# A change to a kernel

A Trainium2 kernel in Tile for eight cores. Each change is traced through the code before it is run; then its result is given, and at the end why.

## The inputs

From the reference program:

~~~python
kernel_name = 'mk_audio_tower_d1_tok_audfeat512_r4_466a31'
~~~

The reference program's inputs, by name, type and shape, before any split over the cores:

~~~text
x: bfloat16 [8, 750, 128]
L0_tok_W1: bfloat16 [128, 512]
L0_tok_b1: bfloat16 [512]
L0_tok_W2: bfloat16 [512, 512]
L0_tok_b2: bfloat16 [512]
L0_tok_W3: bfloat16 [512, 1]
L0_tok_b3: bfloat16 [1]
L0_attn_norm_w: bfloat16 [1, 1, 128]
L0_attn_w_qkv: bfloat16 [128, 1536]
L0_attn_mem_kv: bfloat16 [2, 8, 64, 8]
L0_attn_w_out: bfloat16 [512, 128]
L0_attn_b_out: bfloat16 [128]
L0_attn_out_norm_w: bfloat16 [1, 1, 128]
L0_ffn_switch_w: bfloat16 [16, 128]
L0_ffn_switch_b: bfloat16 [16]
L0_ffn_expert_w: bfloat16 [16, 128, 128]
L0_ffn_expert_b: bfloat16 [16, 128]
~~~

## The kernel

This version passes the check below.

~~~python
import numpy as np
import ml_dtypes
import concourse.bass as bass
import concourse.tile as tile
from concourse import mybir
from concourse.libnrt import PhysicalAddress, get_dma_mask_from_physical, logical_to_physical_core_id
F32 = mybir.dt.float32
BF16 = mybir.dt.bfloat16
AF = mybir.ActivationFunctionType
OP = mybir.AluOpType
AX = mybir.AxisListType
T, C, H, G, E = 750, 128, 512, 375, 16
NJ, NI, P = 6, 3, 125
CAP = 225.0
LN2 = float(np.log(2.0))
ALL = ("core_a", "core_b", "hbm")
ENG = 8
PIECES = ((0, 20), (20, 55), (55, 90), (90, 125))
def _to_rank0(arm):
    dst = logical_to_physical_core_id(arm.logical - arm.logical % 8, arm.node_id_4, trn_type="TRN2")
    free = get_dma_mask_from_physical(arm.pa.phys, dst)
    engines = [e for e in range(16) if free >> e & 1][-ENG:]
    assert len(engines) == ENG and dst // 8 == arm.pa.phys // 8
    return PhysicalAddress.from_phys(dst), sum(1 << e for e in engines)
def input_shard_spec():
    return {"x": (ALL, None, None)}
def _consts():
    bf = ml_dtypes.bfloat16
    k = np.arange(128)
    ident = np.eye(128)
    tstrict = (k[:, None] < k[None, :]).astype(np.float64)
    tincl = (k[:, None] <= k[None, :]).astype(np.float64)
    e8t = np.stack([(2 * m + k[:, None] // 64 == np.arange(8)[None, :]) for m in range(4)], axis=1).reshape(128, 32)
    e8 = np.zeros((128, 512))
    e8[0:8] = np.arange(512)[None, :] // 64 == np.arange(8)[:, None]
    ones = np.ones((128, 128))
    rev = np.broadcast_to(np.concatenate([15.0 - np.arange(E), 3.0 - np.arange(E) // 4]), (128, 2 * E))
    cb = np.concatenate([tstrict, tincl, ones, ones / 128.0, e8t, e8, rev, -ident], axis=1).astype(bf)
    r = np.arange(8)
    before = (r[None, :, None] < r[:, None, None]) * np.ones((1, 1, 128))
    return ident.astype(bf), cb, before.astype(np.float32).reshape(64, 128)
def kernel(tc, ins, outs):
    nc = tc.nc
    x = ins["x"]
    out = outs[0]
    idn, cbn, befn = _consts()
    id_d = nc.inline_tensor(idn, name="cid")
    cb_d = nc.inline_tensor(cbn, name="cbf")
    bef_d = nc.inline_tensor(befn, name="cbef")
    ET = mybir.EngineType
    order = {ET.PE, ET.Activation, ET.DVE, ET.SP}
    with tc.sbuf_pool(name="const", bufs=1) as cp, tc.sbuf_pool(name="work", bufs=1) as wp, tc.manual_schedule(engines=order):
        def sb(shape, dt, name):
            return wp.tile(shape, dt, name=name)
        nc.scalar.preload_act_table_set("gelu_and_others")
        xs = cp.tile([P, NJ, C], BF16, name="xs")
        nc.sync.dma_start(out=xs[:], in_=x[0].rearrange("(p j) c -> p j c", j=NJ))
        identt = cp.tile([128, 128], BF16, name="identt")
        nc.scalar.dma_start(out=identt[:], in_=id_d[:])
        ident = identt[:]
        w1 = cp.tile([C, H], BF16, name="w1")
        nc.sync.dma_start(out=w1[:], in_=ins["L0_tok_W1"][:])
        b1r = cp.tile([4, 128], BF16, name="b1r")
        nc.scalar.dma_start(out=b1r[:], in_=ins["L0_tok_b1"].rearrange("(a b) -> a b", a=4))
        w2 = cp.tile([128, 4, H], BF16, name="w2")
        w2v = ins["L0_tok_W2"].rearrange("(k p) n -> p k n", p=128)
        nc.sync.dma_start(out=w2[:, 0:2], in_=w2v[:, 0:2])
        smA = cp.tile([8, 128], BF16, name="smA")
        nc.scalar.dma_start(out=smA[0:4], in_=ins["L0_tok_b2"].rearrange("(a b) -> a b", a=4))
        nc.sync.dma_start(out=smA[4:8], in_=ins["L0_tok_W3"].rearrange("(a b) o -> a (b o)", a=4))
        nc.sync.dma_start(out=w2[:, 2:4], in_=w2v[:, 2:4])
        warm = sb([128, 512], BF16, "warm")
        nc.vector.memset(warm[:], 0.0)
        xsh = cp.tile([P, 1, C], BF16, name="xsh")
        nc.vector.memset(xsh[:], 0.0)
        nc.gpsimd.dma_start(out=xsh[0:P - 1], in_=x[0, NJ:].rearrange("(p j) c -> p j c", j=NJ)[:, 0:1])
        cb = cp.tile([128, cbn.shape[1]], BF16, name="cb")
        nc.sync.dma_start(out=cb[:], in_=cb_d[:])
        smB = cp.tile([17, 128], BF16, name="smB")
        nc.gpsimd.dma_start(out=smB[0:1], in_=ins["L0_attn_norm_w"][0])
        nc.gpsimd.dma_start(out=smB[1:17], in_=ins["L0_ffn_switch_w"][:])
        b3 = cp.tile([P, 1], BF16, name="b3")
        nc.gpsimd.dma_start(out=b3[:], in_=ins["L0_tok_b3"].rearrange("(a o) -> a o", a=1).broadcast_to([P, 1]))
        wqkv = cp.tile([C, 1536], BF16, name="wqkv")
        nc.sync.dma_start(out=wqkv[:], in_=ins["L0_attn_w_qkv"][:])
        mem = cp.tile([128, 2, 4, 8], BF16, name="mem")
        nc.gpsimd.dma_start(out=mem[:], in_=ins["L0_attn_mem_kv"].rearrange("t (m h) c n -> (h c) t m n", h=2))
        wout = cp.tile([128, 4, C], BF16, name="wout")
        nc.sync.dma_start(out=wout[:], in_=ins["L0_attn_w_out"].rearrange("(m p) o -> p m o", p=128))
        wob = cp.tile([P, C], BF16, name="wob")
        nc.gpsimd.dma_start(out=wob[:], in_=ins["L0_attn_out_norm_w"][0].broadcast_to([P, C]))
        bout = cp.tile([1, C], BF16, name="bout")
        nc.gpsimd.dma_start(out=bout[:], in_=ins["L0_attn_b_out"].rearrange("(a o) -> a o", a=1))
        sbias = cp.tile([1, E], BF16, name="sbias")
        nc.gpsimd.dma_start(out=sbias[:], in_=ins["L0_ffn_switch_b"].rearrange("(a o) -> a o", a=1))
        eb = cp.tile([E, C], BF16, name="eb")
        nc.gpsimd.dma_start(out=eb[:], in_=ins["L0_ffn_expert_b"][:])
        ew = cp.tile([128, E, C], BF16, name="ew")
        nc.sync.dma_start(out=ew[:], in_=ins["L0_ffn_expert_w"].rearrange("e f d -> f e d"))
        pid = nc.sync.partition_id()
        bef = cp.tile([8, 128], F32, name="bef")
        nc.sync.dma_start(out=bef[:], in_=bef_d[bass.ds(pid * 8, 8), :])
        tstr = cb[:, 0:128]
        tinc = cb[:, 128:256]
        ones = cb[:, 256:384]
        ones128 = cb[:, 384:512]
        e8t = cb[:, 512:544].rearrange("p (m h) -> p m h", m=4)
        e8 = cb[0:8, 544:1056]
        rev2 = cb[0:P, 1056:1088].rearrange("p (a e) -> p a e", a=2)
        rev = cb[0:P, 1056:1072]
        nident = cb[:, 1088:1216]
        ngv = sb([P, G], F32, "ngv")
        nc.gpsimd.iota(ngv[:], pattern=[[-1, NI], [-NI, P]], base=0, channel_multiplier=0, allow_small_or_imprecise_dtypes=True)
        tstr_f = sb([P, P], F32, "tstr_f")
        ones375_f = sb([P, P], F32, "ones375_f")
        nc.gpsimd.memset(ones375_f[:], 1.0 / 375.0)
        nc.gpsimd.tensor_copy(out=tstr_f[:], in_=tstr[0:P, 0:P])
        hb3 = sb([P, 1], F32, "hb3")
        nc.gpsimd.tensor_scalar(out=hb3[:], in0=b3[:], scalar1=0.5, scalar2=None, op0=OP.mult)
        eps5 = sb([P, 1], F32, "eps5")
        nc.gpsimd.memset(eps5[:], 1e-5)
        onej = sb([P, NJ], F32, "onej")
        nc.gpsimd.memset(onej[:], 1.0)
        xn = sb([128, 384], BF16, "xn")
        nc.gpsimd.memset(xn[:], 0.0)
        mvp = sb([128, 4, 128], BF16, "mvp")
        nc.gpsimd.memset(mvp[:], 0.0)
        nc.gpsimd.tensor_copy(out=mvp[:, :, 119:127], in_=mem[:, 1])
        bd = sb([128, 4, 128], BF16, "bd")
        nc.gpsimd.memset(bd[:], 0.0)
        every = sb([P, 8, NI * C], BF16, "every")
        wobf = sb([P, C], F32, "wobf")
        nc.gpsimd.tensor_copy(out=wobf[:], in_=wob[:])
        ekT = sb([128, 4, 384], BF16, "ekT")
        nc.gpsimd.memset(ekT[:], 0.0)
        nc.gpsimd.memset(every[:], 0.0)
        xT = sb([C, NJ, P], BF16, "xT")
        b1T = sb([128, 4], F32, "b1T")
        b2T = sb([128, 4], F32, "b2T")
        w3T = sb([128, 4], BF16, "w3T")
        swT = sb([128, 16], BF16, "swT")
        nw = sb([128, 1], F32, "nw")
        h1 = sb([128, 4, 2, G], BF16, "h1")
        h2 = sb([128, 4, 2, G], BF16, "h2")
        xneg = sb([P, NJ, C], BF16, "xneg")
        xc = sb([P, NJ + 1, C], BF16, "xc")
        xcneg = sb([P, NJ, C], BF16, "xcneg")
        ewT = sb([128, E, C], BF16, "ewT")
        mu = sb([P, NJ], F32, "mu")
        mu7 = sb([P, 1], F32, "mu7")
        wq2 = sb([C, 1536], BF16, "wq2")
        h2v = h2[:].rearrange("h k s q -> h k (s q)")
        th = sb([P, NJ], F32, "th")
        with tc.psum_pool(name="ps1", bufs=1, reuse_waits="tile") as pp:
            wps = pp.tile([128, 2, 512], F32, name="wps", tag="l1", bufs=3)
            def fill(n, w=512):
                for _ in range(n):
                    nc.tensor.matmul(wps[:, 0, 0:w], lhsT=warm[:, 0:128], rhs=warm[:, 0:w], start=True, stop=True)
            fill(5)
            xps = [pp.tile([C, 3, 128], BF16, name="xps%d" % s, tag="sm", bufs=2) for s in range(2)]
            for j in range(NJ):
                nc.tensor.transpose(xps[j // 3][:, j % 3, 0:P], xs[:, j, :], ident[0:P, 0:P])
            nc.vector.tensor_copy(out=xT[:, 0:3], in_=xps[0][:, :, 0:P])
            nc.scalar.copy(out=xT[:, 3:6], in_=xps[1][:, :, 0:P])
            fill(1, 256)
            xTf = xT[:].rearrange("c j p -> c (j p)")
            hps_ = {}
            def l1(m):
                hp = pp.tile([128, 2, 512], F32, name="hp", tag="l1", bufs=3)
                for s in range(2):
                    if m == 0 and s == 1:
                        sps = pp.tile([128, 8], BF16, name="sps", tag="sm", bufs=2)
                        nc.tensor.transpose(sps[:, 0:4], b1r[:], ident[0:4, 0:4])
                        nc.vector.tensor_copy(out=b1T[:], in_=sps[:, 0:4])
                    nc.tensor.matmul(hp[:, s, 0:G], lhsT=w1[:, m * 128:(m + 1) * 128], rhs=xTf[:, s * G:(s + 1) * G], start=True, stop=True)
                nc.scalar.activation(out=h1[:, m], in_=hp[:, :, 0:G], func=AF.Gelu, bias=b1T[:, m:m + 1])
            def l2(m, ks):
                if m not in hps_:
                    hps_[m] = pp.tile([128, 2, 512], F32, name="hq%d" % m, tag="l1", bufs=3)
                for k in ks:
                    for s in range(2):
                        nc.tensor.matmul(hps_[m][:, s, 0:G], lhsT=w2[:, k, m * 128:(m + 1) * 128], rhs=h1[:, k, s], start=(k == 0), stop=(k == 3))
            def g2(m):
                nc.scalar.activation(out=h2[:, m], in_=hps_[m][:, :, 0:G], func=AF.Gelu, bias=b2T[:, m:m + 1])
            l1(0)
            l1(1)
            spt = pp.tile([128, 8], BF16, name="spt", tag="sm", bufs=2)
            nc.tensor.transpose(spt[:], smA[:], ident[0:8, 0:8])
            nc.vector.tensor_copy(out=b2T[:], in_=spt[:, 0:4])
            nc.vector.tensor_copy(out=w3T[:], in_=spt[:, 4:8])
            nc.vector.tensor_reduce(out=mu[:], in_=xs[:], axis=AX.X, op=OP.add)
            nc.vector.tensor_scalar(out=mu[:], in0=mu[:], scalar1=1.0 / C, scalar2=None, op0=OP.mult)
            for j in range(NJ):
                nc.vector.tensor_scalar(out=xc[:, j], in0=xs[:, j], scalar1=mu[:, j:j + 1], scalar2=None, op0=OP.subtract)
            nc.vector.tensor_reduce(out=mu7[:], in_=xsh[:], axis=AX.X, op=OP.add)
            nc.vector.tensor_scalar(out=mu7[:], in0=mu7[:], scalar1=1.0 / C, scalar2=None, op0=OP.mult)
            nc.vector.tensor_scalar(out=xc[:, NJ], in0=xsh[:, 0], scalar1=mu7[:], scalar2=None, op0=OP.subtract)
            nc.vector.tensor_scalar(out=xcneg[:], in0=xc[:, 1:], scalar1=-1.0, scalar2=None, op0=OP.mult)
            nc.vector.tensor_scalar(out=xneg[:, 0:5], in0=xs[:, 1:], scalar1=-1.0, scalar2=None, op0=OP.mult)
            nc.vector.tensor_scalar(out=xneg[:, 5:], in0=xsh[:], scalar1=-1.0, scalar2=None, op0=OP.mult)
            l1(2)
            l1(3)
            l2(0, [0, 1, 2])
            spb = pp.tile([128, 32], BF16, name="spb", tag="sm", bufs=2)
            l2(1, [0, 1])
            l2(0, [3])
            g2(0)
            l2(1, [2, 3])
            g2(1)
            l2(2, [0, 1, 2, 3])
            g2(2)
            nc.tensor.transpose(spb[:, 0:17], smB[:], ident[0:17, 0:17])
            nc.vector.tensor_copy(out=swT[:], in_=spb[:, 1:17])
            nc.vector.tensor_copy(out=nw[:], in_=spb[:, 0:1])
            nc.vector.tensor_scalar(out=wq2[:], in0=wqkv[:], scalar1=nw[:], scalar2=None, op0=OP.mult)
            l2(3, [0, 1, 2, 3])
            g2(3)
            lp = pp.tile([P, NJ], F32, name="lp", tag="l1", bufs=3)
            def logit(k):
                for j in range(NJ):
                    nc.tensor.matmul(lp[:, j:j + 1], lhsT=h2v[:, k, j * P:(j + 1) * P], rhs=w3T[:, k:k + 1],
                                     start=(k == 0 and j == 0), stop=(k == 3), skip_group_check=True)
            logit(0)
            logit(1)
            logit(2)
            logit(3)
            nc.scalar.activation(out=th[:], in_=lp[:], func=AF.Tanh, bias=hb3[:], scale=0.5)
            nc.scalar.preload_act_table_set("natural_log_exp_and_others")
        pfx = sb([P, NJ], F32, "pfx")
        cs = sb([P, NJ], F32, "cs")
        rt = sb([P, 1], F32, "rt")
        fb = sb([P, NJ, G], BF16, "fb")
        hn = sb([P, NI, C], F32, "hn")
        sq = sb([128, G], BF16, "sq")
        rs = sb([128, G], F32, "rs")
        lnv = sb([128, G], F32, "lnv")
        negk = sb([128, 4], F32, "negk")
        negq = sb([P, NI, 8], BF16, "negq")
        ek = sb([128, 4, 3, 128], BF16, "ek")
        vb = sb([128, 3, 512], BF16, "vb")
        eq = sb([128, 4, G], BF16, "eq")
        qn = sb([128, 4, G], BF16, "qn")
        rq = sb([8, G], BF16, "rq")
        nqT = sb([8, G], BF16, "nqT")
        rqn = sb([P, NI, 8], BF16, "rqn")
        mm = sb([128, 4, C], BF16, "mm")
        ksum = sb([128, 4], F32, "ksum")
        rk = sb([128, 4], F32, "rk")
        with tc.psum_pool(name="ps2", bufs=1, reuse_waits="tile") as pp:
            def bank(b, shape, dt=F32, name="t"):
                return pp.tile(shape, dt, name=name, tag="b%d" % b)
            def fill2(b, n):
                ft = bank(b, [128, 512], name="ft")
                for _ in range(n):
                    nc.tensor.matmul(ft[:], lhsT=warm[:, 0:128], rhs=warm[:], start=True, stop=True)
            tps8 = [bank(b, [128, 8, C], BF16, name="etp%d" % b) for b in (6, 7)]
            def etr(h):
                for q in range(8):
                    nc.tensor.transpose(tps8[h][:, q], ew[:, h * 8 + q], ident)
            def eev(h):
                nc.vector.tensor_copy(out=ewT[:, h * 8:h * 8 + 8], in_=tps8[h][:])
            fill2(5, 3)
            nc.vector.tensor_tensor_scan(out=pfx[:], data0=onej[:], data1=th[:], initial=0.0, op0=OP.add, op1=OP.add)
            tot = bank(2, [P, 2], name="tot")
            op_ = bank(4, [P, 2], name="op_")
            nc.tensor.matmul(tot[:, 0:1], lhsT=ones375_f[:], rhs=pfx[:, NJ - 1:NJ], start=True, stop=True)
            nc.tensor.matmul(op_[:, 0:1], lhsT=tstr_f[:], rhs=pfx[:, NJ - 1:NJ], start=True, stop=True)
            etr(0)
            fill2(5, 1)
            etr(1)
            nc.vector.reciprocal(out=rt[:], in_=tot[:, 0:1])
            nc.vector.tensor_scalar(out=cs[:], in0=pfx[:], scalar1=op_[:, 0:1], scalar2=rt[:], op0=OP.add, op1=OP.mult)
            hps = bank(3, [128, 512], name="hps")
            ffs = {}
            for j in (0, 2, 4):
                ffs[j] = sb([P, G], BF16, "ff%d" % j)
                nc.scalar.activation(out=ffs[j][:], in_=ngv[:], func=AF.Relu, bias=cs[:, j:j + 1])
            for n, j in enumerate((1, 0, 3, 2, 5, 4)):
                if j % 2:
                    ff = sb([P, G], BF16, "ff%d" % j)
                    nc.vector.tensor_scalar(out=ff[:], in0=ngv[:], scalar1=cs[:, j:j + 1], scalar2=1.0, op0=OP.add, op1=OP.min)
                    nc.vector.tensor_scalar(out=fb[:, j], in0=ff[:], scalar1=0.0, scalar2=None, op0=OP.max)
                else:
                    nc.vector.tensor_scalar(out=fb[:, j], in0=ffs[j][:], scalar1=1.0, scalar2=None, op0=OP.min)
                nc.tensor.matmul(hps[:, 0:G], lhsT=xc[:, j], rhs=fb[:, j], start=(n == 0), stop=False)
                nc.tensor.matmul(hps[:, 0:G], lhsT=xcneg[:, j], rhs=fb[:, j], start=False, stop=(n == NJ - 1))
            hnp = bank(5, [P, 512], name="hnp")
            qts = []
            vps = [bank((4, 6, 7)[i], [128, 128], name="vps%d" % i) for i in range(NI)]
            eev(0)
            eev(1)
            nats = []
            for i in range(NI):
                for j in range(NJ):
                    nats.append((hnp[:, i * 128:(i + 1) * 128], fb[:, j, i * P:(i + 1) * P], xs[:, j], j == 0, False))
                    nats.append((hnp[:, i * 128:(i + 1) * 128], fb[:, j, i * P:(i + 1) * P], xneg[:, j], False, j == NJ - 1))
            def nat(n):
                for _ in range(n):
                    o, l, r, st, sp = nats.pop(0)
                    nc.tensor.matmul(o, lhsT=l, rhs=r, start=st, stop=sp)
            def ln_sq(i):
                c = slice(i * P, (i + 1) * P)
                nc.scalar.activation(out=sq[:, c], in_=hps[:, c], func=AF.Square)
                nc.tensor.matmul(vps[i][:, 0:P], lhsT=ones128, rhs=sq[:, c], start=True, stop=True)
            def ln_xn(i):
                c = slice(i * P, (i + 1) * P)
                nc.scalar.activation(out=lnv[:, c], in_=vps[i][:, 0:P], func=AF.Ln, scale=float(2.0 ** 40))
                nc.scalar.activation(out=rs[:, c], in_=lnv[:, c], func=AF.Exp, scale=-0.5, bias=20.0 * LN2)
                nc.vector.scalar_tensor_tensor(out=xn[:, c], in0=rs[:, c], scalar=float(np.sqrt(128e29)), in1=hps[:, c], op0=OP.min, op1=OP.mult)
            def qnat(i):
                qt = bank((0, 1, 4)[i], [P, 512], name="qt%d" % i)
                nc.tensor.matmul(qt[:], lhsT=xn[:, i * P:(i + 1) * P], rhs=wq2[:, 0:512], start=True, stop=True)
                nc.vector.tensor_reduce(out=negq[:, i], in_=qt[:].rearrange("p (h d) -> p h d", h=8), axis=AX.X, op=OP.max, negate=True)
            vts = []
            def vnat(t):
                vt = bank((2, 6, 7)[t], [128, 512], name="vt%d" % t)
                nc.tensor.matmul(vt[:], lhsT=xn[:, t * 128:(t + 1) * 128], rhs=wq2[:, 1024:1536], start=True, stop=True)
                if t == 2:
                    for m in range(4):
                        nc.tensor.matmul(vt[:, m * 128:(m + 1) * 128], lhsT=mvp[:, m], rhs=ident, start=False, stop=True, skip_group_check=True)
                vts.append(vt)
            nat(6)
            ln_sq(0)
            ln_sq(1)
            ln_sq(2)
            nat(18)
            ln_xn(0)
            ln_xn(1)
            ln_xn(2)
            qnat(0)
            qnat(1)
            qnat(2)
            vnat(0)
            nc.scalar.copy(out=vb[:, 0], in_=vts[0][:])
            KB = (2, 1, 0, 3)
            kts = {}
            def kmat(m):
                kt = bank(KB[m], [128, 512], name="kt%d" % m)
                nc.tensor.matmul(kt[:, 0:G], lhsT=wq2[:, 512 + m * 128:512 + (m + 1) * 128], rhs=xn[:, 0:G], start=True, stop=True)
                nc.tensor.matmul(kt[:, G:G + 8], lhsT=ident, rhs=mem[:, 0, m], start=True, stop=True)
                kts[m] = kt
            qTs = {}
            def qmat(m):
                qT = bank((5, 4, 6, 7)[m], [128, 512], name="qT%d" % m)
                qTs[m] = qT
                nc.tensor.matmul(qT[:, 0:G], lhsT=wq2[:, m * 128:(m + 1) * 128], rhs=xn[:, 0:G], start=True, stop=True)
            def qsub(m):
                nc.tensor.matmul(qTs[m][:, 0:G], lhsT=e8[:, m * 128:(m + 1) * 128], rhs=nqT[:], start=False, stop=True, skip_group_check=True)
            kmat(3)
            kmat(2)
            vnat(1)
            nc.scalar.copy(out=vb[:, 1], in_=vts[1][:])
            vnat(2)
            nc.scalar.copy(out=vb[:, 2], in_=vts[2][:])
            nqp = bank(6, [8, NI, 128], BF16, name="nqp")
            for i in range(NI):
                nc.tensor.transpose(nqp[:, i, 0:P], negq[:, i], ident[0:P, 0:P])
            kmat(1)
            qmat(1)
            kmat(0)
            qmat(3)
            nat(12)
            def kmax(m):
                nc.vector.tensor_reduce(out=negk[:, m:m + 1], in_=kts[m][:, 0:G + 8], axis=AX.X, op=OP.max, negate=True)
            def kexp(m):
                nc.scalar.activation(out=ekT[:, m, 0:G + 8], in_=kts[m][:, 0:G + 8], func=AF.Exp, bias=negk[:, m:m + 1], accum_out=ksum[:, m:m + 1])
            tps = {}
            def ktr(m):
                tps[m] = bank(KB[m], [128, 3, 128], BF16, name="ktp%d" % m)
                for t in range(3):
                    nc.tensor.transpose(tps[m][:, t], ekT[:, m, t * 128:(t + 1) * 128], ident)
            def kev(m):
                nc.vector.tensor_copy(out=ek[:, m], in_=tps[m][:])
            kmax(3)
            nc.vector.tensor_copy(out=nqT[:].rearrange("h (i p) -> h i p", i=NI), in_=nqp[:, :, 0:P])
            kmax(2)
            kmax(1)
            kmax(0)
            qsub(1)
            qsub(3)
            qmat(2)
            qsub(2)
            qmat(0)
            qsub(0)
            def qexp(m):
                nc.scalar.activation(out=eq[:, m], in_=qTs[m][:, 0:G], func=AF.Exp)
            kexp(3)
            nc.scalar.copy(out=hn[:].rearrange("p i c -> p (i c)"), in_=hnp[:, 0:384])
            qexp(1)
            qexp(3)
            qexp(2)
            qexp(0)
            kexp(2)
            kexp(1)
            kexp(0)
            ktr(3)
            kev(3)
            nc.vector.reciprocal(out=rk[:, 3:4], in_=ksum[:, 3:4])
            sn = bank(5, [P, NI, 8], name="sn")
            for m in (1, 3, 2, 0):
                for i in range(NI):
                    nc.tensor.matmul(sn[:, i], lhsT=eq[:, m, i * P:(i + 1) * P], rhs=e8t[:, m], start=(m == 1 and i == 0), stop=(m == 0), skip_group_check=True)
            with nc.allow_low_precision("softmax weights are bf16"):
                nc.vector.reciprocal(out=rqn[:], in_=sn[:])
            ktr(2)
            kev(2)
            rqp = bank(5, [8, NI, 128], BF16, name="rqp")
            for i in range(NI):
                nc.tensor.transpose(rqp[:, i, 0:P], rqn[:, i], ident[0:P, 0:P])
            nc.vector.tensor_copy(out=rq[:].rearrange("h (i p) -> h i p", i=NI), in_=rqp[:, :, 0:P])
            ktr(1)
            fill2(3, 2)
            kev(1)
            rbs = {}
            def rbm(m):
                rb = bank((4, 6, 7, 5)[m], [128, 512], name="rb%d" % m)
                rbs[m] = rb
                nc.tensor.matmul(rb[:, 0:G], lhsT=e8[:, m * 128:(m + 1) * 128], rhs=rq[:], start=True, stop=True)
            def qnm(m):
                nc.vector.tensor_tensor(out=qn[:, m], in0=rbs[m][:, 0:G], in1=eq[:, m], op=OP.mult)
            rbm(0)
            rbm(1)
            qnm(0)
            ktr(0)
            rbm(3)
            rbm(2)
            kev(0)
            qnm(1)
            nc.vector.reciprocal(out=rk[:, 0:3], in_=ksum[:, 0:3])
            nc.vector.tensor_scalar(out=rk[:], in0=rk[:], scalar1=1.0 / 8.0, scalar2=None, op0=OP.mult)
            qnm(3)
            qnm(2)
            cts = [bank(0, [128, 2, 128], name="ct0"), bank(3, [128, 2, 128], name="ct1")]
            mps = [bank(2, [128, 2, C], name="mp0"), bank(1, [128, 2, C], name="mp1")]
            for m in (3, 2, 1, 0):
                for t in range(3):
                    nc.tensor.matmul(cts[m // 2][:, m % 2], lhsT=vb[:, t, m * 128:(m + 1) * 128], rhs=ek[:, m, t], start=(t == 0), stop=(t == 2))
            for d in (1, 0):
                nc.scalar.copy(out=bd[0:64, 2 * d:2 * d + 2, 0:64], in_=cts[d][0:64, :, 0:64])
                nc.scalar.copy(out=bd[64:128, 2 * d:2 * d + 2, 64:128], in_=cts[d][64:128, :, 64:128])
            for m in (3, 2, 1, 0):
                nc.tensor.matmul(mps[m // 2][:, m % 2], lhsT=bd[:, m], rhs=wout[:, m], start=True, stop=True)
            for m in (3, 2):
                nc.scalar.activation(out=mm[:, m], in_=mps[1][:, m % 2], func=AF.Copy, scale=rk[:, m:m + 1])
            for m in (1, 0):
                nc.vector.tensor_scalar(out=mm[:, m], in0=mps[0][:, m % 2], scalar1=rk[:, m:m + 1], scalar2=None, op0=OP.mult)
            aos = [bank((4, 6, 7)[i], [P, C], name="ao%d" % i) for i in range(NI)]
            for i in range(NI):
                nc.tensor.matmul(aos[i][:], lhsT=ones[0:1, 0:P], rhs=bout[:], start=True, stop=False)
            for m in (3, 2, 1, 0):
                for i in range(NI):
                    nc.tensor.matmul(aos[i][:], lhsT=qn[:, m, i * P:(i + 1) * P], rhs=mm[:, m], start=False, stop=(m == 0))
            ss = sb([P, NI], F32, "ss")
            rs2 = sb([P, NI], F32, "rs2")
            sqs = sb([P, NI, C], BF16, "sqs")
            hr = sb([P, NI, C], F32, "hr")
            ow = sb([P, NI, C], F32, "ow")
            xf = sb([P, NI, C], BF16, "xf")
            nxf = sb([P, NI, C], BF16, "nxf")
            xfT = sb([128, G], BF16, "xfT")
            st6 = sb([P, NI, 6], F32, "st6")
            mv2 = sb([P, NI, 2], F32, "mv2")
            rstd = sb([P, NI], F32, "rstd")
            xp = [bank(5, [128, 2, 128], BF16, name="xp0"), bank(2, [128, 2, 128], BF16, name="xp1")]
            lg = bank(1, [P, NI, E], name="lg")
            for i in range(NI):
                nc.scalar.activation(out=sqs[:, i], in_=aos[i][:], func=AF.Square, accum_out=ss[:, i:i + 1])
            nc.scalar.activation(out=rs2[:], in_=ss[:], func=AF.Ln, scale=float(2.0 ** 40))
            nc.scalar.activation(out=rs2[:], in_=rs2[:], func=AF.Exp, scale=-0.5, bias=20.0 * LN2)
            nc.vector.tensor_scalar(out=rs2[:], in0=rs2[:], scalar1=1e12, scalar2=float(np.sqrt(128.0)), op0=OP.min, op1=OP.mult)
            def scl(i):
                nc.vector.scalar_tensor_tensor(out=ow[:, i], in0=aos[i][:], scalar=rs2[:, i:i + 1], in1=wobf[:], op0=OP.mult, op1=OP.mult)
            def res(i):
                nc.vector.tensor_add(out=hr[:, i], in0=ow[:, i], in1=hn[:, i])
            def stat(i):
                nc.vector.bn_stats(out=st6[:, i], in_=hr[:, i])
            def aggr(i):
                nc.vector.bn_aggr(out=mv2[:, i], in_=st6[:, i])
            def rst(i, n):
                nc.scalar.activation(out=rstd[:, i:i + n], in_=mv2[:, i:i + n, 1], func=AF.Ln, bias=eps5[:])
                nc.scalar.activation(out=rstd[:, i:i + n], in_=rstd[:, i:i + n], func=AF.Exp, scale=-0.5)
            nc.tensor.matmul(lg[:], lhsT=ones[0:1, 0:P], rhs=sbias[:].unsqueeze(1).broadcast_to([1, NI, E]), start=True, stop=False, skip_group_check=True)
            fill2(3, 10)
            scl(0)
            scl(1)
            res(0)
            res(1)
            stat(0)
            stat(1)
            scl(2)
            aggr(0)
            aggr(1)
            rst(0, 2)
            res(2)
            stat(2)
            aggr(2)
            rst(2, 1)
            for i in range(NI):
                nc.vector.tensor_scalar(out=xf[:, i], in0=hr[:, i], scalar1=mv2[:, i, 0:1], scalar2=rstd[:, i:i + 1], op0=OP.subtract, op1=OP.mult)
                nc.tensor.transpose(xp[i // 2][:, i % 2, 0:P], xf[:, i], ident[0:P, 0:P])
            xfTv = xfT[:].rearrange("c (i p) -> c i p", i=NI)
            nc.scalar.copy(out=xfTv[:, 0:2], in_=xp[0][:, :, 0:P])
            nc.vector.tensor_copy(out=xfTv[:, 2], in_=xp[1][:, 0, 0:P])
            for i in range(NI):
                nc.tensor.matmul(lg[:, i], lhsT=xfT[:, i * P:(i + 1) * P], rhs=swT[:], start=False, stop=True, skip_group_check=True)
            fill2(3, 4)
            nc.gpsimd.tensor_scalar(out=nxf[:], in0=xf[:], scalar1=-1.0, scalar2=None, op0=OP.mult)
            mx = sb([P, NI], F32, "mx")
            lc = sb([P, NI, E], F32, "lc")
            le = sb([P, NI, E], F32, "le")
            rr = sb([P, NI, 2, E], BF16, "rr")
            rg = sb([P, NI, 2], BF16, "rg")
            oh = sb([P, NI, E], BF16, "oh")
            om = sb([P, NI, 4], F32, "om")
            rev3 = rev.unsqueeze(1).broadcast_to([P, NI, E])
            nc.vector.tensor_reduce(out=mx[:], in_=lg[:], axis=AX.X, op=OP.max)
            for i in range(NI):
                nc.vector.scalar_tensor_tensor(out=rr[:, i], in0=lg[:, i].unsqueeze(1).broadcast_to([P, 2, E]), scalar=mx[:, i:i + 1], in1=rev2, op0=OP.is_ge, op1=OP.mult)
            nc.vector.tensor_reduce(out=rg[:], in_=rr[:], axis=AX.X, op=OP.max)
            rbp = bank(2, [128, 512], name="rbp")
            for i in range(NI):
                nc.tensor.matmul(rbp[:, i * P:(i + 1) * P], lhsT=rg[:, i, 1:2].broadcast_to([P, 128]), rhs=ident[0:P, 0:P], start=True, stop=True)
            nc.vector.tensor_tensor(out=oh[:], in0=rev3, in1=rg[:, :, 0:1].broadcast_to([P, NI, E]), op=OP.is_equal)
            nc.vector.tensor_tensor(out=lc[:], in0=lg[:], in1=mx[:].unsqueeze(2).broadcast_to([P, NI, E]), op=OP.subtract)
            nc.vector.tensor_reduce(out=om[:], in_=oh[:].rearrange("p i (g l) -> p i l g", l=4), axis=AX.X, op=OP.add)
            cps = bank(1, [1, E], name="cps")
            for i in range(NI):
                nc.tensor.matmul(cps[:], lhsT=ones[0:P, 0:1], rhs=oh[:, i], start=(i == 0), stop=(i == NI - 1))
            cnt = sb([1, E], F32, "cnt")
            nc.scalar.copy(out=cnt[:], in_=cps[:])
            call = sb([8, E], F32, "call")
            with tc.collective(replica_groups=[list(range(8))], shared_outs=[call[:]], sems=1) as cc:
                (recv,) = cc.sems
                inc = cc.remote_dma_broadcast_einops(call[:], cnt[:], remote_sem=recv, repeat="R p f -> S (R p) f")
                cc.wait_inc(recv, inc, acquire=[call[:]])
            nc.scalar.activation(out=le[:], in_=lc[:], func=AF.Exp)
            ohT = sb([E, NI, 128], BF16, "ohT")
            otp = bank(5, [E, NI, 128], BF16, name="otp")
            for i in range(NI):
                nc.tensor.transpose(otp[:, i, 0:P], oh[:, i], ident[0:P, 0:P])
            nc.scalar.copy(out=ohT[:, :, 0:P], in_=otp[:, :, 0:P])
            xm = sb([128, 4, G], BF16, "xm")
            ys = [bank((4, 6, 7)[i], [P, 4, C], name="ys%d" % i) for i in range(NI)]
            yp = sb([P, NI, 4, C], BF16, "yp")
            pos = bank(3, [P, NI, E], name="pos")
            def mask(i, g):
                c = slice(i * P, (i + 1) * P)
                nc.vector.scalar_tensor_tensor(out=xm[:, g, c], in0=rbp[:, c], scalar=float(3 - g), in1=xfT[:, c], op0=OP.is_equal, op1=OP.mult)
            def expert(i):
                for g in range(4):
                    nc.tensor.matmul(ys[i][:].rearrange("p l c -> p (l c)"), lhsT=xm[:, g, i * P:(i + 1) * P], rhs=ewT[:, 4 * g:4 * g + 4].rearrange("d e f -> d (e f)"), start=(g == 0), stop=(g == 3))
            def dprod(i, l0, l1_):
                nc.vector.tensor_tensor(out=yp[:, i, l0:l1_], in0=ys[i][:, l0:l1_], in1=om[:, i, l0:l1_].unsqueeze(2).broadcast_to([P, l1_ - l0, C]), op=OP.mult)
            def aprod(i, l0, l1_):
                for l in range(l0, l1_):
                    nc.scalar.activation(out=yp[:, i, l], in_=ys[i][:, l], func=AF.Copy, scale=om[:, i, l:l + 1])
            pr = sb([P, NI], F32, "pr")
            base = sb([P, NI, C], F32, "base")
            pw = sb([P, NI, E], F32, "pw")
            psel = sb([P, NI], F32, "psel")
            ka = sb([P, NI], F32, "ka")
            ob = sb([P, NI, C], BF16, "ob")
            for i in (0, 1):
                for g in range(4):
                    mask(i, g)
            expert(0)
            for i2 in range(NI):
                nc.tensor.matmul(pos[:], lhsT=tstr[0:P, 0:P], rhs=oh[:, i2:i2 + 1].broadcast_to([P, NI, E]), start=(i2 == 0), stop=False, skip_group_check=True)
            for i2 in range(NI):
                nc.tensor.matmul(pos[:, i2:], lhsT=ident[0:P, 0:P], rhs=oh[:, i2:i2 + 1].broadcast_to([P, NI - i2, E]), start=False, stop=False, skip_group_check=True)
            expert(1)
            nc.tensor.matmul(pos[:], lhsT=bef[:, 0:P], rhs=call[:].unsqueeze(1).broadcast_to([8, NI, E]), start=False, stop=True, skip_group_check=True)
            nc.vector.tensor_reduce(out=pr[:], in_=le[:], axis=AX.X, op=OP.add)
            mask(2, 0)
            nc.vector.reciprocal(out=pr[:], in_=pr[:])
            mask(2, 1)
            mask(2, 2)
            mask(2, 3)
            for i in range(NI):
                nc.gpsimd.tensor_scalar(out=base[:, i], in0=xf[:, i], scalar1=pr[:, i:i + 1], scalar2=None, op0=OP.mult)
                nc.gpsimd.tensor_add(out=base[:, i], in0=base[:, i], in1=hr[:, i])
            expert(2)
            aprod(0, 0, 4)
            dd = [bank((0, 1, 5)[i], [P, C], name="dd%d" % i) for i in range(NI)]
            for i in range(NI):
                nc.tensor.matmul(dd[i][:], lhsT=ident[0:P, 0:P], rhs=nxf[:, i], start=True, stop=False)
            for i in range(NI):
                nc.tensor.matmul(dd[i][:], lhsT=ohT[:, i, 0:P], rhs=eb[:], start=False, stop=False)
            def total(i):
                for l in range(4):
                    nc.tensor.matmul(dd[i][:], lhsT=ident[0:P, 0:P], rhs=yp[:, i, l], start=False, stop=(l == 3))
            def final(i):
                nc.vector.scalar_tensor_tensor(out=ob[:, i], in0=dd[i][:], scalar=ka[:, i:i + 1], in1=base[:, i], op0=OP.mult, op1=OP.add)
            dprod(1, 0, 2)
            nc.vector.tensor_tensor(out=pw[:], in0=pos[:], in1=oh[:], op=OP.mult)
            dprod(1, 2, 4)
            nc.vector.tensor_reduce(out=psel[:], in_=pw[:], axis=AX.X, op=OP.add)
            dprod(2, 0, 2)
            aprod(2, 2, 4)
            nc.vector.scalar_tensor_tensor(out=ka[:], in0=psel[:], scalar=CAP + 0.5, in1=pr[:], op0=OP.is_lt, op1=OP.mult)
            for i in range(NI):
                total(i)
                final(i)
            with tc.collective(replica_groups=[list(range(8))], shared_outs=[every[:]], sems=len(PIECES)) as cc:
                for arm in tc.SwitchCoreId([ET.Pool]):
                    rank = arm.logical % 8
                    if not rank:
                        cc.wait_entry_barrier(synchronizes=[every[:]])
                    for (p0, p1), recv in zip(PIECES, cc.sems):
                        if rank:
                            dst, mask = _to_rank0(arm)
                            cc.remote_dma_fused([bass.RemoteDMATransfer(
                                dma_engine_mask=mask, srcs=[ob[p0:p1].rearrange("p i c -> p (i c)")],
                                dsts=[bass.Dst(every[p0:p1, rank], rid=dst.rid, pnc=dst.pnc, write_sem=recv.sem)], alu_op=bass.HOSTGEN_ALU_COPY)])
                        else:
                            cc.wait_inc(recv, 7 * ENG, acquire=[every[p0:p1]])
            ov = out.rearrange("r (p i) c -> p r (i c)", i=NI)
            nc.scalar.dma_start(out=ov[:, 0], in_=ob[:].rearrange("p i c -> p (i c)"))
            for p0, p1 in PIECES:
                nc.sync.dma_start(out=ov[p0:p1, 1:8], in_=every[p0:p1, 1:8])
~~~

## The check

Each version is built for the chip and then run in the instruction-level simulator with its race detector on. The run must end, and the outputs must be finite and agree with the reference within bounds. A version can fail by a data race, a semaphore race, a deadlock, NaN or inf, wrong values, a read of memory that it has not written, or a refusal by the build. The simulator fills memory that was never written with NaN and refuses most reads of bytes that still belong to an earlier tile. Tile gives a tile its slot at its first write; tiles of one tag take their slots in the order in which the code first writes them, while other ready work may be reordered; a deadlock over slots is found when the kernel is built.

## Change 1, to the kernel above

~~~diff
--- before.py
+++ after.py
@@ -35,7 +35,7 @@
     e8[0:8] = np.arange(512)[None, :] // 64 == np.arange(8)[:, None]
     ones = np.ones((128, 128))
     rev = np.broadcast_to(np.concatenate([15.0 - np.arange(E), 3.0 - np.arange(E) // 4]), (128, 2 * E))
-    cb = np.concatenate([tstrict, tincl, ones, ones / 128.0, e8t, e8, rev, -ident], axis=1).astype(bf)
+    cb = np.concatenate([tstrict, tincl, ones, ones / 128.0, 8.0 * e8t, e8, rev, -ident], axis=1).astype(bf)
     r = np.arange(8)
     before = (r[None, :, None] < r[:, None, None]) * np.ones((1, 1, 128))
     return ident.astype(bf), cb, before.astype(np.float32).reshape(64, 128)
@@ -142,7 +142,7 @@
         nw = sb([128, 1], F32, "nw")
         h1 = sb([128, 4, 2, G], BF16, "h1")
         h2 = sb([128, 4, 2, G], BF16, "h2")
-        xneg = sb([P, NJ, C], BF16, "xneg")
+        xneg = sb([P, C], BF16, "xneg")
         xc = sb([P, NJ + 1, C], BF16, "xc")
         xcneg = sb([P, NJ, C], BF16, "xcneg")
         ewT = sb([128, E, C], BF16, "ewT")
@@ -196,8 +196,7 @@
             nc.vector.tensor_scalar(out=mu7[:], in0=mu7[:], scalar1=1.0 / C, scalar2=None, op0=OP.mult)
             nc.vector.tensor_scalar(out=xc[:, NJ], in0=xsh[:, 0], scalar1=mu7[:], scalar2=None, op0=OP.subtract)
             nc.vector.tensor_scalar(out=xcneg[:], in0=xc[:, 1:], scalar1=-1.0, scalar2=None, op0=OP.mult)
-            nc.vector.tensor_scalar(out=xneg[:, 0:5], in0=xs[:, 1:], scalar1=-1.0, scalar2=None, op0=OP.mult)
-            nc.vector.tensor_scalar(out=xneg[:, 5:], in0=xsh[:], scalar1=-1.0, scalar2=None, op0=OP.mult)
+            nc.vector.tensor_scalar(out=xneg[:], in0=xsh[:, 0], scalar1=-1.0, scalar2=None, op0=OP.mult)
             l1(2)
             l1(3)
             l2(0, [0, 1, 2])
@@ -230,6 +229,7 @@
         cs = sb([P, NJ], F32, "cs")
         rt = sb([P, 1], F32, "rt")
         fb = sb([P, NJ, G], BF16, "fb")
+        fd = sb([P, NJ, G], BF16, "fd")
         hn = sb([P, NI, C], F32, "hn")
         sq = sb([128, G], BF16, "sq")
         rs = sb([128, G], F32, "rs")
@@ -282,57 +282,73 @@
                     nc.vector.tensor_scalar(out=fb[:, j], in0=ff[:], scalar1=0.0, scalar2=None, op0=OP.max)
                 else:
                     nc.vector.tensor_scalar(out=fb[:, j], in0=ffs[j][:], scalar1=1.0, scalar2=None, op0=OP.min)
+                if j in (0, 2):
+                    nc.gpsimd.tensor_tensor(out=fd[:, j + 1], in0=fb[:, j + 1], in1=fb[:, j], op=OP.subtract)
                 nc.tensor.matmul(hps[:, 0:G], lhsT=xc[:, j], rhs=fb[:, j], start=(n == 0), stop=False)
                 nc.tensor.matmul(hps[:, 0:G], lhsT=xcneg[:, j], rhs=fb[:, j], start=False, stop=(n == NJ - 1))
             hnp = bank(5, [P, 512], name="hnp")
-            qts = []
             vps = [bank((4, 6, 7)[i], [128, 128], name="vps%d" % i) for i in range(NI)]
-            eev(0)
+            nc.scalar.copy(out=ewT[:, 0:8], in_=tps8[0][:])
             eev(1)
+            for j in (2, 4, 5):
+                nc.vector.tensor_tensor(out=fd[:, j], in0=fb[:, j], in1=fb[:, j - 1], op=OP.subtract)
             nats = []
-            for i in range(NI):
-                for j in range(NJ):
-                    nats.append((hnp[:, i * 128:(i + 1) * 128], fb[:, j, i * P:(i + 1) * P], xs[:, j], j == 0, False))
-                    nats.append((hnp[:, i * 128:(i + 1) * 128], fb[:, j, i * P:(i + 1) * P], xneg[:, j], False, j == NJ - 1))
+            vt2 = bank(2, [128, 512], name="vt2")
+            for m in range(4):
+                nc.tensor.matmul(vt2[:, m * 128:(m + 1) * 128], lhsT=mvp[:, m], rhs=ident, start=(m == 0), stop=False, skip_group_check=True)
+            for f, j, r in ((fb, 0, xs[:, 0]), (fb, 5, xneg[:]), (fd, 1, xs[:, 1]), (fd, 2, xs[:, 2]), (fd, 3, xs[:, 3]), (fd, 4, xs[:, 4]), (fd, 5, xs[:, 5])):
+                for i in range(NI):
+                    nats.append((hnp[:, i * 128:(i + 1) * 128], f[:, j, i * P:(i + 1) * P], r))
             def nat(n):
                 for _ in range(n):
-                    o, l, r, st, sp = nats.pop(0)
-                    nc.tensor.matmul(o, lhsT=l, rhs=r, start=st, stop=sp)
+                    st, sp = len(nats) == 21, len(nats) <= 3
+                    o, l, r = nats.pop(0)
+                    nc.tensor.matmul(o, lhsT=l, rhs=r, start=st, stop=sp, skip_group_check=True)
             def ln_sq(i):
                 c = slice(i * P, (i + 1) * P)
                 nc.scalar.activation(out=sq[:, c], in_=hps[:, c], func=AF.Square)
                 nc.tensor.matmul(vps[i][:, 0:P], lhsT=ones128, rhs=sq[:, c], start=True, stop=True)
-            def ln_xn(i):
+            def ln_ln(i):
                 c = slice(i * P, (i + 1) * P)
                 nc.scalar.activation(out=lnv[:, c], in_=vps[i][:, 0:P], func=AF.Ln, scale=float(2.0 ** 40))
+            def ln_rs(i):
+                c = slice(i * P, (i + 1) * P)
                 nc.scalar.activation(out=rs[:, c], in_=lnv[:, c], func=AF.Exp, scale=-0.5, bias=20.0 * LN2)
                 nc.vector.scalar_tensor_tensor(out=xn[:, c], in0=rs[:, c], scalar=float(np.sqrt(128e29)), in1=hps[:, c], op0=OP.min, op1=OP.mult)
+            qts = []
             def qnat(i):
                 qt = bank((0, 1, 4)[i], [P, 512], name="qt%d" % i)
                 nc.tensor.matmul(qt[:], lhsT=xn[:, i * P:(i + 1) * P], rhs=wq2[:, 0:512], start=True, stop=True)
-                nc.vector.tensor_reduce(out=negq[:, i], in_=qt[:].rearrange("p (h d) -> p h d", h=8), axis=AX.X, op=OP.max, negate=True)
-            vts = []
+                qts.append(qt)
+            def qmax(i):
+                nc.vector.tensor_reduce(out=negq[:, i], in_=qts[i][:].rearrange("p (h d) -> p h d", h=8), axis=AX.X, op=OP.max, negate=True)
+            vts = [bank((7, 6)[t], [128, 512], name="vt%d" % t) for t in (0, 1)] + [vt2]
             def vnat(t):
-                vt = bank((2, 6, 7)[t], [128, 512], name="vt%d" % t)
-                nc.tensor.matmul(vt[:], lhsT=xn[:, t * 128:(t + 1) * 128], rhs=wq2[:, 1024:1536], start=True, stop=True)
-                if t == 2:
-                    for m in range(4):
-                        nc.tensor.matmul(vt[:, m * 128:(m + 1) * 128], lhsT=mvp[:, m], rhs=ident, start=False, stop=True, skip_group_check=True)
-                vts.append(vt)
-            nat(6)
-            ln_sq(0)
-            ln_sq(1)
-            ln_sq(2)
-            nat(18)
-            ln_xn(0)
-            ln_xn(1)
-            ln_xn(2)
+                nc.tensor.matmul(vts[t][:], lhsT=xn[:, t * 128:(t + 1) * 128], rhs=wq2[:, 1024:1536], start=(t < 2), stop=True, skip_group_check=True)
+            def vcopy(t):
+                nc.scalar.copy(out=vb[:, t], in_=vts[t][:])
+            for i in range(NI):
+                ln_sq(i)
+            nat(21)
+            ln_ln(0)
+            ln_ln(1)
+            ln_rs(0)
+            ln_ln(2)
+            ln_rs(1)
+            ln_rs(2)
+            nc.scalar.copy(out=hn[:].rearrange("p i c -> p (i c)"), in_=hnp[:, 0:384])
             qnat(0)
             qnat(1)
+            vnat(0)
+            vcopy(0)
             qnat(2)
-            vnat(0)
-            nc.scalar.copy(out=vb[:, 0], in_=vts[0][:])
-            KB = (2, 1, 0, 3)
+            vnat(1)
+            vcopy(1)
+            vnat(2)
+            vcopy(2)
+            for i in range(NI):
+                qmax(i)
+            KB = (5, 2, 6, 3)
             kts = {}
             def kmat(m):
                 kt = bank(KB[m], [128, 512], name="kt%d" % m)
@@ -341,25 +357,32 @@
                 kts[m] = kt
             qTs = {}
             def qmat(m):
-                qT = bank((5, 4, 6, 7)[m], [128, 512], name="qT%d" % m)
+                qT = bank((1, 0, 4, 7)[m], [128, 512], name="qT%d" % m)
                 qTs[m] = qT
                 nc.tensor.matmul(qT[:, 0:G], lhsT=wq2[:, m * 128:(m + 1) * 128], rhs=xn[:, 0:G], start=True, stop=True)
+            nqp = bank(5, [8, NI, 128], BF16, name="nqp")
             def qsub(m):
                 nc.tensor.matmul(qTs[m][:, 0:G], lhsT=e8[:, m * 128:(m + 1) * 128], rhs=nqT[:], start=False, stop=True, skip_group_check=True)
+            def nqt(i):
+                nc.tensor.transpose(nqp[:, i, 0:P], negq[:, i], ident[0:P, 0:P])
+            nqTv = nqT[:].rearrange("h (i p) -> h i p", i=NI)
             kmat(3)
+            qmat(1)
+            nqt(0)
+            qmat(3)
+            nqt(1)
+            nc.scalar.copy(out=nqTv[:, 0:2], in_=nqp[:, 0:2, 0:P])
             kmat(2)
-            vnat(1)
-            nc.scalar.copy(out=vb[:, 1], in_=vts[1][:])
-            vnat(2)
-            nc.scalar.copy(out=vb[:, 2], in_=vts[2][:])
-            nqp = bank(6, [8, NI, 128], BF16, name="nqp")
-            for i in range(NI):
-                nc.tensor.transpose(nqp[:, i, 0:P], negq[:, i], ident[0:P, 0:P])
+            nqt(2)
+            nc.scalar.copy(out=nqTv[:, 2], in_=nqp[:, 2, 0:P])
+            qmat(0)
             kmat(1)
-            qmat(1)
+            qsub(1)
+            qsub(3)
+            qsub(0)
+            qmat(2)
             kmat(0)
-            qmat(3)
-            nat(12)
+            qsub(2)
             def kmax(m):
                 nc.vector.tensor_reduce(out=negk[:, m:m + 1], in_=kts[m][:, 0:G + 8], axis=AX.X, op=OP.max, negate=True)
             def kexp(m):
@@ -372,66 +395,60 @@
             def kev(m):
                 nc.vector.tensor_copy(out=ek[:, m], in_=tps[m][:])
             kmax(3)
-            nc.vector.tensor_copy(out=nqT[:].rearrange("h (i p) -> h i p", i=NI), in_=nqp[:, :, 0:P])
             kmax(2)
             kmax(1)
             kmax(0)
-            qsub(1)
-            qsub(3)
-            qmat(2)
-            qsub(2)
-            qmat(0)
-            qsub(0)
             def qexp(m):
                 nc.scalar.activation(out=eq[:, m], in_=qTs[m][:, 0:G], func=AF.Exp)
             kexp(3)
-            nc.scalar.copy(out=hn[:].rearrange("p i c -> p (i c)"), in_=hnp[:, 0:384])
             qexp(1)
             qexp(3)
+            qexp(0)
             qexp(2)
-            qexp(0)
             kexp(2)
             kexp(1)
             kexp(0)
-            ktr(3)
-            kev(3)
-            nc.vector.reciprocal(out=rk[:, 3:4], in_=ksum[:, 3:4])
-            sn = bank(5, [P, NI, 8], name="sn")
-            for m in (1, 3, 2, 0):
+            sn = bank(0, [P, NI, 8], name="sn")
+            def qsum(m):
                 for i in range(NI):
-                    nc.tensor.matmul(sn[:, i], lhsT=eq[:, m, i * P:(i + 1) * P], rhs=e8t[:, m], start=(m == 1 and i == 0), stop=(m == 0), skip_group_check=True)
-            with nc.allow_low_precision("softmax weights are bf16"):
-                nc.vector.reciprocal(out=rqn[:], in_=sn[:])
-            ktr(2)
-            kev(2)
-            rqp = bank(5, [8, NI, 128], BF16, name="rqp")
-            for i in range(NI):
-                nc.tensor.transpose(rqp[:, i, 0:P], rqn[:, i], ident[0:P, 0:P])
-            nc.vector.tensor_copy(out=rq[:].rearrange("h (i p) -> h i p", i=NI), in_=rqp[:, :, 0:P])
-            ktr(1)
-            fill2(3, 2)
-            kev(1)
+                    nc.tensor.matmul(sn[:, i], lhsT=eq[:, m, i * P:(i + 1) * P], rhs=e8t[:, m], start=(m == 1 and i == 0), stop=(m == 2), skip_group_check=True)
             rbs = {}
             def rbm(m):
-                rb = bank((4, 6, 7, 5)[m], [128, 512], name="rb%d" % m)
+                rb = bank({3: 7, 1: 4, 0: 0, 2: 1}[m], [128, 512], name="rb%d" % m)
                 rbs[m] = rb
                 nc.tensor.matmul(rb[:, 0:G], lhsT=e8[:, m * 128:(m + 1) * 128], rhs=rq[:], start=True, stop=True)
             def qnm(m):
                 nc.vector.tensor_tensor(out=qn[:, m], in0=rbs[m][:, 0:G], in1=eq[:, m], op=OP.mult)
+            qsum(1)
+            qsum(3)
+            qsum(0)
+            fill2(7, 3)
+            qsum(2)
+            with nc.allow_low_precision("softmax weights are bf16"):
+                nc.vector.reciprocal(out=rqn[:], in_=sn[:])
+            ktr(3)
+            kev(3)
+            rqp = bank(1, [8, NI, 128], BF16, name="rqp")
+            for i in range(NI):
+                nc.tensor.transpose(rqp[:, i, 0:P], rqn[:, i], ident[0:P, 0:P])
+            nc.vector.tensor_copy(out=rq[:].rearrange("h (i p) -> h i p", i=NI), in_=rqp[:, :, 0:P])
+            rbm(3)
+            qnm(3)
+            ktr(2)
+            rbm(1)
+            kev(2)
+            qnm(1)
             rbm(0)
-            rbm(1)
+            ktr(1)
+            kev(1)
             qnm(0)
+            rbm(2)
             ktr(0)
-            rbm(3)
-            rbm(2)
             kev(0)
-            qnm(1)
-            nc.vector.reciprocal(out=rk[:, 0:3], in_=ksum[:, 0:3])
-            nc.vector.tensor_scalar(out=rk[:], in0=rk[:], scalar1=1.0 / 8.0, scalar2=None, op0=OP.mult)
-            qnm(3)
             qnm(2)
-            cts = [bank(0, [128, 2, 128], name="ct0"), bank(3, [128, 2, 128], name="ct1")]
-            mps = [bank(2, [128, 2, C], name="mp0"), bank(1, [128, 2, C], name="mp1")]
+            nc.vector.reciprocal(out=rk[:], in_=ksum[:])
+            cts = [bank(7, [128, 2, 128], name="ct0"), bank(3, [128, 2, 128], name="ct1")]
+            mps = [bank(2, [128, 2, C], name="mp0"), bank(6, [128, 2, C], name="mp1")]
             for m in (3, 2, 1, 0):
                 for t in range(3):
                     nc.tensor.matmul(cts[m // 2][:, m % 2], lhsT=vb[:, t, m * 128:(m + 1) * 128], rhs=ek[:, m, t], start=(t == 0), stop=(t == 2))
@@ -444,7 +461,7 @@
                 nc.scalar.activation(out=mm[:, m], in_=mps[1][:, m % 2], func=AF.Copy, scale=rk[:, m:m + 1])
             for m in (1, 0):
                 nc.vector.tensor_scalar(out=mm[:, m], in0=mps[0][:, m % 2], scalar1=rk[:, m:m + 1], scalar2=None, op0=OP.mult)
-            aos = [bank((4, 6, 7)[i], [P, C], name="ao%d" % i) for i in range(NI)]
+            aos = [bank((4, 1, 0)[i], [P, C], name="ao%d" % i) for i in range(NI)]
             for i in range(NI):
                 nc.tensor.matmul(aos[i][:], lhsT=ones[0:1, 0:P], rhs=bout[:], start=True, stop=False)
             for m in (3, 2, 1, 0):
@@ -462,7 +479,7 @@
             mv2 = sb([P, NI, 2], F32, "mv2")
             rstd = sb([P, NI], F32, "rstd")
             xp = [bank(5, [128, 2, 128], BF16, name="xp0"), bank(2, [128, 2, 128], BF16, name="xp1")]
-            lg = bank(1, [P, NI, E], name="lg")
+            lg = bank(6, [P, NI, E], name="lg")
             for i in range(NI):
                 nc.scalar.activation(out=sqs[:, i], in_=aos[i][:], func=AF.Square, accum_out=ss[:, i:i + 1])
             nc.scalar.activation(out=rs2[:], in_=ss[:], func=AF.Ln, scale=float(2.0 ** 40))
@@ -523,7 +540,7 @@
             nc.vector.tensor_tensor(out=oh[:], in0=rev3, in1=rg[:, :, 0:1].broadcast_to([P, NI, E]), op=OP.is_equal)
             nc.vector.tensor_tensor(out=lc[:], in0=lg[:], in1=mx[:].unsqueeze(2).broadcast_to([P, NI, E]), op=OP.subtract)
             nc.vector.tensor_reduce(out=om[:], in_=oh[:].rearrange("p i (g l) -> p i l g", l=4), axis=AX.X, op=OP.add)
-            cps = bank(1, [1, E], name="cps")
+            cps = bank(3, [1, E], name="cps")
             for i in range(NI):
                 nc.tensor.matmul(cps[:], lhsT=ones[0:P, 0:1], rhs=oh[:, i], start=(i == 0), stop=(i == NI - 1))
             cnt = sb([1, E], F32, "cnt")
@@ -540,7 +557,7 @@
                 nc.tensor.transpose(otp[:, i, 0:P], oh[:, i], ident[0:P, 0:P])
             nc.scalar.copy(out=ohT[:, :, 0:P], in_=otp[:, :, 0:P])
             xm = sb([128, 4, G], BF16, "xm")
-            ys = [bank((4, 6, 7)[i], [P, 4, C], name="ys%d" % i) for i in range(NI)]
+            ys = [bank((4, 1, 0)[i], [P, 4, C], name="ys%d" % i) for i in range(NI)]
             yp = sb([P, NI, 4, C], BF16, "yp")
             pos = bank(3, [P, NI, E], name="pos")
             def mask(i, g):
@@ -581,7 +598,7 @@
                 nc.gpsimd.tensor_add(out=base[:, i], in0=base[:, i], in1=hr[:, i])
             expert(2)
             aprod(0, 0, 4)
-            dd = [bank((0, 1, 5)[i], [P, C], name="dd%d" % i) for i in range(NI)]
+            dd = [bank((7, 6, 5)[i], [P, C], name="dd%d" % i) for i in range(NI)]
             for i in range(NI):
                 nc.tensor.matmul(dd[i][:], lhsT=ident[0:P, 0:P], rhs=nxf[:, i], start=True, stop=False)
             for i in range(NI):
~~~

### Trace

1. Hunks in order.
 - `_consts`: the `e8t` columns of `cb` become 8.
 - `xneg` shrinks from [P,6,C] to [P,C] and now holds only `-xsh`.
 - New `fd` [P,6,G] BF16. `fd` 1 and 3 are formed on gpsimd, `fd` 2, 4 and 5 on vector. `eev(0)` becomes a scalar copy.
 - `nats` becomes 21 matmuls with one start. `vt2` (bank 2) is seeded by `mvp` first.
 - `ln_xn` splits into `ln_ln` and `ln_rs`. `qmax` is split from `qnat`. The `hn` copy moves up.
 - `vts` move to banks 7, 6, 2. `KB` is (5,2,6,3), `qT` banks are (1,0,4,7), `nqp` is in 5.
 - `nqT` is now two scalar copies. `sn` is in 0, `rqp` in 1, `rb` in {3:7,1:4,0:0,2:1}, with `fill2(7,3)`. `rk` loses its /8.
 - `ct0` is in 7, `mp1` and `lg` in 6, `ao` and `ys` in (4,1,0), `cps` in 3, `dd` in (7,6,5).

2. Scale. `sn` sums `eq` against `8.0 * e8t`, so `rqn` is 1/(8·sum) and `qn` carries 1/8. The `rk` line that multiplied by 1/8 is gone. `qn` meets `mm` = `mps`·`rk` in `aos`, so the product keeps exactly one 1/8. 8 and 1/8 are powers of two, so BF16 rounding is unchanged. `e8`, used by `rbm` and `qsub`, is not scaled. This closes.

3. Algebra of `nats`. The old sum is Σ f_j(xs_j − xs_{j+1}) for j=0..5, where xs_6 is `xsh`. By parts it is f_0·xs_0 − f_5·xsh + Σ_{j=1..5}(f_j − f_{j−1})·xs_j. The tuple lists (fb,0,xs0), (fb,5,xneg), (fd,1..5), and `xneg` is `xsh[:, 0]` times −1. All signs agree. Shapes: lhsT [125,125], rhs [125,128], output [125,128].

4. Who writes `fd`? The loop visits j in 1,0,3,2,5,4. At j=0 `fb[1]` and `fb[0]` exist, giving `fd[1]`. At j=2 `fb[3]` and `fb[2]` exist, giving `fd[3]`. After the loop come `fd[2]=fb2−fb1`, `fd[4]=fb4−fb3`, `fd[5]=fb5−fb4`. `fd[0]` is unwritten, and no tuple names it. The gpsimd operands are all SBUF, as the Trainium skill requires when it bars GpSimd from PSUM.

5. Rounding of `fd`. `fb` lies in [0,1]; a difference can need more than eight bits, so the error is at most 2^-9 per term. `fb` itself already carries rounding of that size. `hn` feeds the residual and hence the expert choice, so a near-tie could flip for a token. The attention path still uses `xc`/`xcneg` and is untouched. This is a small numerical risk with no systematic shift.

6. `hnp` bits. At trip 1 `len(nats)` is 21, so start is true for i=0. The Trainium skill's PSUM page says that this clears the bits of the whole bank over the written quadrants, here all four. Trips 2 and 3 (i=1, 2) write other columns without start; their bits are clear, so they overwrite. Trip 4 onward accumulates; trips 19 to 21 have `len(nats)` 3, 2, 1, so stop is true. Would a second start wipe a partial sum? There is none. Columns 0 to 383 are all written before the `hn` copy.

7. `vt2`. m=0 starts and clears bank 2; m=1..3 find clear bits and overwrite columns 128–511. `vnat(2)` has `start=(t < 2)` false, so it adds onto all 512 columns, where bits are set. Could another tile touch bank 2 in between? `tot` comes before (read by `rt`), and `kt1` waits for `vcopy(2)`. `mvp` is filled by gpsimd from `mem`, with no dependence on PE. Rows 119–126 of tile 2 are positions 375–382, where `xn` is zero. Closes.

8. Slots by tag, in first-write order, with the last reader before each handover:
 - b0: `qt0` (`qmax(0)`), `qT1` (`qexp(1)`), `sn` (reciprocal), `rb0` (`qnm(0)`), `ao2`, `ys2`.
 - b1: `qt1` (`qmax(1)`), `qT0` (`qexp(0)`), `rqp` (`rq` copy), `rb2` (`qnm(2)`), `ao1`, `ys1`.
 - b2: `tot`, `vt2`, `kt1` (`kexp(1)`), `ktp1` (`kev(1)`), `mp0` (`mm`), `xp1`, `rbp`.
 - b3: `hps` (`ln_rs(2)`), `kt3`, `ktp3`, `ct1`, two `ft`, `cps` (`cnt`), `pos`.
 - b4: `op_`, `vps0`, `qt2` (`qmax(2)`), `qT2` (`qexp(2)`), `rb1`, `ao0`, `ys0`.
 - b5: two `ft`, `hnp` (`hn` copy), `nqp` (second `nqTv` copy), `kt0`, `ktp0`, `xp0`, `otp`, `dd2`.
 - b6: `etp6` (scalar copy), `vps1`, `vt1` (`vcopy(1)`), `kt2`, `ktp2`, `mp1`, `lg`, `dd1`.
 - b7: `etp7` (`eev(1)`), `vps2`, `vt0` (`vcopy(0)`), `qT3`, `ft`, `rb3`, `ct0`, `dd0`.
 Each handover's last reader precedes the new first write in the code.

9. Can the fixed engine orders still form a cycle?
 - PE runs `kmat(3)`, `qmat(1)` (needs `qmax(0)`), `nqt(0)` (needs the `hn` copy), `qmat(3)` (needs `vcopy(0)`), `nqt(1)`, `kmat(2)`, `nqt(2)`, `qmat(0)`, `kmat(1)`, the qsubs, `qmat(2)`, `kmat(0)`, `qsub(2)`.
 - Vector runs `qmax` 0..2, then `kmax` 3..0, and no PE step in that span waits on `kmax`.
 - Scalar runs vcopies, two `nqTv` copies, `kexp(3)`, `qexp`s, then the remaining `kexp`s. The first `nqTv` copy needs only `nqt(0)` and `nqt(1)`, both earlier on PE.
 - `nqt(2)` writes the bank that copy reads; Tile serializes same-bank pairs of two engines within a tensor, so PE waits for a scalar step that already has its inputs.
 No edge points backward.

10. Middle stretch. PE: `qsum(1)`, `qsum(3)`, `qsum(0)`, `fill2(7,3)` (after `qexp(3)`), `qsum(2)`, `ktr(3)`, `rqp`, `rbm(3)`, `ktr(2)`, `rbm(1)`, `rbm(0)`, `ktr(1)`, `rbm(2)`, `ktr(0)`. Vector: reciprocal, `kev(3)`, `rq` copy, `qnm(3)`, `kev(2)`, `qnm(1)`, `kev(1)`, `qnm(0)`, `kev(0)`, `qnm(2)`, `rk`. `qnm(3)` needs `rbm(3)`, `kev(2)` needs `ktr(2)`: both are issued earlier on PE. The `sn` start at m=1, i=0 and stop at m=2 fit the order 1,3,0,2. No cycle.

11. `qsub` accumulates with start=False onto `qT` bits set by `qmat`; between them the `nqp` transposes go to bank 5 and the `kmat` starts to banks 5, 2 and 6, none in a pending `qT` bank. `nqT` is fully written, 250 plus 125 columns. Transposes of 125 two-byte elements put a zero at column 125 of each 128-wide slot, which nothing reads.

12. Tail. `cps` in bank 3 waits for the unread `ft`; `pos` waits for the `cnt` copy, which is on scalar before the collective. `lg` in bank 6 follows `mm` 3 and 2. `dd1` follows `lc`, the last read of `lg`; `dd0` follows the `bd` copies of `ct0`. `ys` in (4,1,0) follow `scl`. All readers precede. Space: `fd` adds 4500 bytes and `xneg` returns 1280 per partition, which is small.

13. Weighing. No race, missing write, bank clash or cycle is left. The riskiest new access is `vnat(2)` adding onto the early seed of `vt2`; `start=(t < 2)` together with the `start=(m == 0)` seeding closes it. What remains is the rounding of `fd` in step 5, which is small. The forecast is a pass.

Verdict before the run: it passes the check (chance of passing: 88 in 100).

### Result

The version passed the check.

## Why change 1 passed

A near version deadlocked:

~~~text
concourse.bass_interp.DeadlockException: Deadlock detected!
Tile qT1_476 (needed by I-477, InstMatmult from kernel.py::360) is waiting for a slot of tag 'b0' of pool 'ps2' (bufs=1); all of that tag's slots are held by qt0_460.
If the tiles on a line above must be live at the same time, raise bufs= for their tag or give some of them another tag.
Core 0, ins I-478, InstMatmult from kernel.py::365 deadlocked waiting for instruction I-477, InstMatmult from kernel.py::360 to start in instruction I-478
Core 0, ins I-480, InstMatmult from kernel.py::360 deadlocked waiting for instruction I-478, InstMatmult from kernel.py::365 to start in instruction I-480
[cut]
~~~

From that version to this one:

~~~diff
--- before.py
+++ after.py
@@ -347,4 +347,6 @@
             vnat(2)
             vcopy(2)
+            for i in range(NI):
+                qmax(i)
             KB = (5, 2, 6, 3)
             kts = {}
@@ -393,6 +395,4 @@
             def kev(m):
                 nc.vector.tensor_copy(out=ek[:, m], in_=tps[m][:])
-            for i in range(NI):
-                qmax(i)
             kmax(3)
             kmax(2)
~~~

The place most easily broken is bank 0. `qt0` holds the only `b0` slot (`bufs=1`) until its reader `qmax(0)` has run, and `qT1`, first written in `qmat(1)`, needs that slot. In this version the loop calling `qmax(i)` stands before `kmat(3)` and `qmat(1)`. The vector reduction needs only `qt0`, so it writes `negq[:, 0]`, frees the slot, and `nqt(0)` then reads a written `negq`.

The near version put the same loop just before `kmax(3)`, after all the `nqt` calls. The message says `qT1` waits for `b0`, held by `qt0`; I-478 waits for I-477, and I-480 for I-478. By the code these are likely `qmat(1)`, `nqt(0)` and `qmat(3)` in PE order. The closing edge is not in the printed part: in code order `nqt(0)` reads `negq` before `qmax(0)` writes it, so the write likely has to wait for that read (WAR). So `qmat(1)` waits for `qmax(0)`, `qmax(0)` for `nqt(0)`, and `nqt(0)` for `qmat(1)`.

The deciding rules are the one-slot tag, from the code and the message, the fixed PE order of `tc.manual_schedule`, and dependency tracking in code order. The deadlock yields no program for a chip; the passing version on a chip is not run.

The trace in hindsight. The forecast was right. Step 8 decided it: its `b0` list, "`qt0` (`qmax(0)`), `qT1`", and its closing rule that the last reader precedes the new first write are what the near version breaks. Step 9 is incomplete: for `nqt(0)` it names the `hn` copy but not `negq`, which `qmax(0)` writes and `nqt(0)` reads, the likely link that closes the near version's cycle. Step 13 ranks the `vt2` seed as riskiest, while the near version failed at the `qmax` placement. The pass settles, for the simulator, the `fd` rounding doubt of step 5. No step rested on left-out lines.

To carry over. When a reduction is split from the matmul that feeds it, check that its call still precedes, in code order, both the first write of the next tile on its input's one-slot tag and every read of its result.
